# A change to a kernel

A Trainium2 kernel in Tile for eight cores. Each change is traced through the code before it is run; then its result is given, and at the end why.

## The inputs

From the reference program:

~~~python
kernel_name = 'mk_perceiver_d1_seqx_r4_036f2e'
~~~

The reference program's inputs, by name, type and shape, before any split over the cores:

~~~text
x: bfloat16 [1, 128, 512]
ctx_2048: bfloat16 [1, 12544, 512]
mask_BxSxS2_ff0: bfloat16 [1, 128, 12544]
L0_xattn_wq: bfloat16 [512, 512]
L0_xattn_bq: bfloat16 [512]
L0_xattn_wk: bfloat16 [512, 512]
L0_xattn_bk: bfloat16 [512]
L0_xattn_wv: bfloat16 [512, 512]
L0_xattn_bv: bfloat16 [512]
L0_xattn_wo: bfloat16 [512, 512]
L0_xattn_bo: bfloat16 [512]
L0_attn_Wq: bfloat16 [512, 256]
L0_attn_Wk: bfloat16 [512, 256]
L0_attn_Wkg1: bfloat16 [512, 16]
L0_attn_Wkg2: bfloat16 [16, 256]
L0_attn_bkg2: bfloat16 [256]
L0_attn_Wv: bfloat16 [512, 512]
L0_attn_Wg: bfloat16 [512, 512]
L0_attn_bg: bfloat16 [512]
L0_attn_Wo: bfloat16 [512, 512]
L0_ffn_gate_w: bfloat16 [16, 512]
L0_ffn_wg: bfloat16 [16, 512, 256]
L0_ffn_wu: bfloat16 [16, 512, 256]
L0_ffn_wd: bfloat16 [16, 256, 512]
~~~

## The kernel

This version passes the check below.

~~~python
from contextlib import ExitStack
import concourse.bass as bass
import concourse.tile as tile
from concourse import mybir
F32 = mybir.dt.float32
BF16 = mybir.dt.bfloat16
ALU = mybir.AluOpType
ACTF = mybir.ActivationFunctionType
AX = mybir.AxisListType
ENG = mybir.EngineType
MAGIC = 12582912.0
SHIFT = 50.0
NK = 1568
NT = 13
KT = [(i * 128, 128) for i in range(12)] + [(1536, 32)]
LEAD = 4
GROUPS = [list(range(8))]
A8 = ("core_a", "core_b", "hbm")
SET_EXPLN = "natural_log_exp_and_others"
SET_TANH = "exp_and_others"
def input_shard_spec():
    return {
        "ctx_2048": (None, A8, None),
        "mask_BxSxS2_ff0": (None, None, A8),
        "L0_attn_Wq": (None, A8),
        "L0_attn_Wk": (None, A8),
        "L0_attn_Wv": (None, A8),
        "L0_attn_Wg": (None, A8),
        "L0_attn_Wkg2": (None, A8),
        "L0_attn_bkg2": (A8,),
        "L0_attn_bg": (A8,),
        "L0_attn_Wo": (A8, None),
        "L0_ffn_wg": (A8, None, None),
        "L0_ffn_wu": (A8, None, None),
        "L0_ffn_wd": (A8, None, None),
    }
def kernel(tc: tile.TileContext, ins: dict, outs: list) -> None:
    nc = tc.nc
    V, S, P, G = nc.vector, nc.scalar, nc.tensor, nc.gpsimd
    SY = nc.sync
    out = outs[0]
    pid = nc.gpsimd.partition_id()
    pid_sp = nc.sync.partition_id()
    with ExitStack() as es:
        const = es.enter_context(tc.sbuf_pool(name="const", bufs=1))
        tmp = es.enter_context(tc.sbuf_pool(name="tmp", bufs=2))
        wk_ps = es.enter_context(tc.psum_pool(name="wkps", bufs=2))
        ats = ExitStack()
        s_pool = ats.enter_context(tc.psum_pool(name="sps", bufs=1))
        o_pool = ats.enter_context(tc.psum_pool(name="ops", bufs=1))
        es.enter_context(tc.manual_schedule(engines={ENG.PE, ENG.DVE, ENG.Activation, ENG.Pool, ENG.SP}))
        made = {}
        def ct(shape, dt, name):
            if name not in made:
                made[name] = const.tile(shape, dt, name=name)
            return made[name]
        def ps(shape, dt, tag="w"):
            pool = {"s": s_pool, "o": o_pool, "w": wk_ps}[tag[0]]
            return pool.tile(shape, dt, name="pt", tag=tag)
        x_bf = ct([128, 512], BF16, "x_bf")
        wn = {nm: ct([128, 4, 512], BF16, nm + "_n") for nm in ("wo",)}
        wT = {nm: ct([128, 4, 512], BF16, "T_" + nm) for nm in ("wq", "wv", "wo")}
        ctx = ins["ctx_2048"][0]
        mask = ins["mask_BxSxS2_ff0"][0]
        mkT = ct([128, 12, 128], BF16, "mkT")
        m_tail = ct([128, 4, 32], BF16, "m_tail")
        brow = ct([8, 128], BF16, "brow")
        cparts = []
        def load_w(eng, nm):
            eng.dma_start(wn[nm][:], ins["L0_xattn_" + nm].rearrange("(a p) c -> p a c", p=128))
        def load_ctxT(a, b, eng=SY):
            t = ct([128, 4, b - a], BF16, f"ctxT{a}")
            eng.dma_start_transpose(t[:], ctx[a:b, :])
            cparts.append((a, b, t))
        def cT(k0, n):
            for a, b, t in cparts:
                if a <= k0 < b:
                    return t[:, :, k0 - a : k0 - a + n]
        wkh = [ct([128, 4, 256], BF16, f"wkh{i}") for i in range(2)]
        wqh = [ct([128, 2, 512], BF16, f"wqh{i}") for i in range(2)]
        wqv = ins["L0_xattn_wq"].rearrange("(a p) c -> p a c", p=128)
        SY.dma_start(x_bf[:], ins["x"][0])
        load_ctxT(0, 256, S)
        SY.dma_start_transpose(wkh[0][:], ins["L0_xattn_wk"][0:256, :])
        SY.dma_start_transpose(wkh[1][:], ins["L0_xattn_wk"][256:512, :])
        S.dma_start(wqh[0][:], wqv[:, 0:2, :])
        S.preload_act_table_set(SET_EXPLN)
        S.dma_start(wqh[1][:], wqv[:, 2:4, :])
        S.dma_start(brow[0:4], ins["L0_xattn_bq"].rearrange("(a p) -> a p", p=128))
        S.dma_start(brow[4:8], ins["L0_xattn_bk"].rearrange("(a p) -> a p", p=128))
        bvo = ct([1, 512], BF16, "bvo")
        load_ctxT(256, 512)
        SY.dma_start_transpose(wT["wv"][:], ins["L0_xattn_wv"][:, :])
        bv_b = ct([128, 512], BF16, "bv_b")
        SY.dma_start(bvo[:], ins["L0_xattn_bv"][:].unsqueeze(0))
        SY.dma_start(bv_b[:], ins["L0_xattn_bv"][:].unsqueeze(0).to_broadcast([128, 512]))
        SY.dma_start_transpose(mkT[:], mask[:, 0:1536])
        load_ctxT(512, 1024)
        load_w(SY, "wo")
        SY.dma_start(m_tail[:], mask[:, 1536:NK].unsqueeze(1).to_broadcast([128, 4, 32]))
        load_ctxT(1024, NK)
        gqk = ct([128, 4, 2, 32], BF16, "gqk")
        SY.dma_start(gqk[:, :, 0, :], ins["L0_attn_Wq"].rearrange("(a p) c -> p a c", p=128))
        SY.dma_start(gqk[:, :, 1, :], ins["L0_attn_Wk"].rearrange("(a p) c -> p a c", p=128))
        gvg = ct([128, 4, 2, 64], BF16, "gvg")
        SY.dma_start(gvg[:, :, 0, :], ins["L0_attn_Wv"].rearrange("(a p) c -> p a c", p=128))
        SY.dma_start(gvg[:, :, 1, :], ins["L0_attn_Wg"].rearrange("(a p) c -> p a c", p=128))
        wkg1 = ct([128, 4, 16], BF16, "wkg1")
        SY.dma_start(wkg1[:], ins["L0_attn_Wkg1"].rearrange("(a p) c -> p a c", p=128))
        wkg2 = ct([16, 32], BF16, "wkg2")
        SY.dma_start(wkg2[:], ins["L0_attn_Wkg2"][:, :])
        bkg2 = ct([32, 1], BF16, "bkg2")
        SY.dma_start(bkg2[:], ins["L0_attn_bkg2"].rearrange("(p a) -> p a", a=1), allow_slow_non_contiguous=True)
        bg_c = ct([64, 1], BF16, "bg_c")
        SY.dma_start(bg_c[:], ins["L0_attn_bg"].rearrange("(p a) -> p a", a=1), allow_slow_non_contiguous=True)
        gwo = ct([64, 512], BF16, "gwo")
        SY.dma_start(gwo[:], ins["L0_attn_Wo"][:, :])
        gate_n = ct([16, 512], BF16, "gate_n")
        SY.dma_start(gate_n[:], ins["L0_ffn_gate_w"][:, :])
        ewg = ct([128, 2, 4, 256], BF16, "ewg")
        ewu = ct([128, 2, 4, 256], BF16, "ewu")
        ewd = ct([128, 2, 2, 512], BF16, "ewd")
        for e in range(2):
            SY.dma_start(ewg[:, e], ins["L0_ffn_wg"][e].rearrange("(a p) i -> p a i", p=128))
            SY.dma_start(ewu[:, e], ins["L0_ffn_wu"][e].rearrange("(a p) i -> p a i", p=128))
            SY.dma_start(ewd[:, e], ins["L0_ffn_wd"][e].rearrange("(a p) h -> p a h", p=128))
        xbs = ct([128, 2, 128], BF16, "xbs")
        for g in range(4):
            SY.dma_start(xbs[32 * g : 32 * g + 32, 1, :], ins["L0_xattn_bo"][g * 128 : (g + 1) * 128].unsqueeze(0).to_broadcast([32, 128]))
            for i in range(2):
                SY.dma_start(xbs[32 * g + 16 * i : 32 * g + 16 * i + 16, 0, :], ins["x"][0, bass.ds(pid_sp * 16, 16), g * 128 : (g + 1) * 128])
        ident = ct([128, 128], BF16, "ident")
        G.memset(ident[:], 1.0)
        G.affine_select(out=ident[:], in_=ident[:], compare_op=ALU.is_equal, fill=0.0, base=0, pattern=[[-1, 128]], channel_multiplier=1)
        identf = ct([128, 128], F32, "identf")
        G.tensor_copy(identf[:], ident[:])
        ones_r = ct([1, 128], BF16, "ones_r")
        G.memset(ones_r[:], 1.0)
        Vt = ct([128, 13, 16, 33], BF16, "Vt")
        G.memset(Vt[:, :, :, 32:33], 1.0)
        triu = ct([128, 128], BF16, "triu")
        G.memset(triu[:], 1.0)
        G.affine_select(out=triu[:], in_=triu[:], compare_op=ALU.is_ge, fill=0.0, base=0, pattern=[[1, 128]], channel_multiplier=-1)
        sel32 = ct([128, 32], BF16, "sel32")
        a16 = ct([128, 64], F32, "a16")
        amat = ct([128, 128], F32, "amat")
        mask4 = ct([128, 4], F32, "mask4")
        qsel = ct([128, 4, 16], F32, "qsel")
        stmp = ct([128, 64], BF16, "stmp")
        G.tensor_tensor(stmp[:], ident[:, 0:64], ident[:, 64:128], ALU.add)
        G.tensor_tensor(stmp[:, 0:32], stmp[:, 0:32], stmp[:, 32:64], ALU.add)
        for i in range(2):
            G.tensor_tensor(sel32[:, 16 * i : 16 * i + 16], stmp[:, 0:16], stmp[:, 16:32], ALU.add)
        G.tensor_tensor(a16[:], identf[:, 0:64], identf[:, 64:128], ALU.add)
        G.tensor_tensor(a16[:, 0:32], a16[:, 0:32], a16[:, 32:64], ALU.add)
        G.memset(mask4[:], 1.0)
        G.affine_select(out=mask4[:], in_=mask4[:], compare_op=ALU.is_ge, fill=0.0, base=0, pattern=[[-32, 4]], channel_multiplier=1)
        G.affine_select(out=mask4[:], in_=mask4[:], compare_op=ALU.is_ge, fill=0.0, base=31, pattern=[[32, 4]], channel_multiplier=-1)
        G.tensor_tensor(qsel[:], a16[:, 0:16].unsqueeze(1).to_broadcast([128, 4, 16]), mask4[:].unsqueeze(2).to_broadcast([128, 4, 16]), ALU.mult)
        G.tensor_copy(amat[:].rearrange("p (b t) -> p b t", t=16), a16[:, 0:16].unsqueeze(1).to_broadcast([128, 8, 16]))
        def absmax(dst, src):
            V.tensor_reduce(out=dst, in_=src, axis=AX.X, op=ALU.max, apply_absolute_value=True)
        def scale_inv(s, inv):
            V.tensor_scalar(s, s, 1.0 / 127.0, 1e-8, ALU.mult, ALU.max)
            V.reciprocal(inv, s)
        def quant2(dst, t, eng=None):
            (eng or V).tensor_scalar(dst, t, MAGIC, 127.0, ALU.subtract, ALU.min)
        def evac_clip(dst, src):
            V.tensor_scalar(dst, src, -127.0, None, ALU.max)
        KTt = ct([128, 4, NK], BF16, "KTt")
        em = ct([128, 13, 128], BF16, "em")
        bcol = ct([128, 8], F32, "bcol")
        def stage_em(g):
            if g < 3:
                S.activation(em[:, 4 * g : 4 * g + 4, :], mkT[:, 4 * g : 4 * g + 4, :], ACTF.Exp)
            else:
                pm = ps([128, 128], BF16)
                P.transpose(pm[:], m_tail[:].rearrange("p g k -> p (g k)"), ident[:])
                S.activation(em[:, 12, :], pm[:], ACTF.Exp)
        def mm_K(t, gs=range(4), pt=None, tag="w"):
            k0, n = KT[t]
            if pt is None:
                pt = ps([128, 4, 128], F32, tag)
            for g in gs:
                for kc in range(4):
                    P.matmul(pt[:, g, :n], wkh[g // 2][:, kc, (g % 2) * 128 : (g % 2) * 128 + 128], cT(k0, n)[:, kc, :], start=(kc == 0), stop=(kc == 3))
            return pt
        def ev_K(t, pt, eng=None):
            k0, n = KT[t]
            if eng is S:
                for g in range(4):
                    S.activation(KTt[:, g, k0 : k0 + n], pt[:, g, :n], ACTF.Identity, bias=bcol[:, 4 + g : 5 + g])
                return
            V.tensor_tensor(KTt[:, :, k0 : k0 + n], pt[:, :, :n], bcol[:, 4:8].unsqueeze(2).to_broadcast([128, 4, n]), ALU.add)
        def mm_V(t, kcs=range(4), pt=None, tag="w"):
            k0, n = KT[t]
            if pt is None:
                pt = ps([128, 16, 32], F32, tag)
            for kc in kcs:
                P.matmul(pt[:n].rearrange("p h d -> p (h d)"), cT(k0, n)[:, kc, :], wT["wv"][:, kc, :], start=(kc == 0), stop=(kc == 3))
            return pt
        def ev_V(t, pt, eng=None):
            k0, n = KT[t]
            if eng is S:
                S.copy(Vt[:n, t, :, 0:32], pt[:n])
                G.tensor_tensor(Vt[:n, t, :, 0:32], Vt[:n, t, :, 0:32], bv_b[:n].rearrange("p (h d) -> p h d", d=32), ALU.add)
            else:
                V.tensor_tensor(Vt[:n, t, :, 0:32], pt[:n], bv_b[:n].rearrange("p (h d) -> p h d", d=32), ALU.add)
        mbad = ct([128, 4], F32, "mbad")
        msum = ct([128, 4], F32, "msum")
        mmax = ct([128, 512], BF16, "mmax")
        mcl = ct([128, 4, 512], BF16, "mcl")
        def mask_gap(c):
            src, n = (mkT[:, 4 * c : 4 * c + 4, :].rearrange("p a q -> p (a q)"), 512) if c < 3 else (m_tail[:, 0, :], 32)
            V.tensor_scalar(mcl[:, c, :n], src, -40.0, -250.0, ALU.min, ALU.max)
            S.activation(mcl[:, c, :n], mcl[:, c, :n], ACTF.Square, bias=145.0, accum_out=msum[:, c : c + 1])
        def mask_max():
            mv3 = mkT[:].rearrange("p (c a) q -> p c (a q)", c=3)
            V.tensor_tensor(mmax[:], mv3[:, 0], mv3[:, 1], ALU.max)
            V.tensor_tensor(mmax[:], mmax[:], mv3[:, 2], ALU.max)
            V.tensor_tensor(mmax[:, :32], mmax[:, :32], m_tail[:, 0, :], ALU.max)
            V.tensor_reduce(out=mbad[:, 0:1], in_=mmax[:], axis=AX.X, op=ALU.max)
        pt = ps([128, 128], F32, "o0")
        for _ in range(32):
            P.matmul(pt[:], ident[:], ident[:], start=True, stop=True)
        sw_o = ct([128, 4], F32, "sw_o")
        iw_o = ct([128, 4], F32, "iw_o")
        wot = ct([128, 4, 512], F32, "wot")
        woz = ct([128, 4, 512], BF16, "woz")
        sw_q = ct([128, 4], F32, "sw_q")
        iw_q = ct([128, 4], F32, "iw_q")
        wqt = ct([128, 4, 512], F32, "wqt")
        wqz = ct([128, 4, 512], BF16, "wqz")
        xqT = ct([128, 4, 128], BF16, "xqT")
        sxb = ct([128, 128], F32, "sxb")
        xn = ct([128, 512], F32, "xn")
        xq = ct([128, 512], BF16, "xq")
        sx = ct([128, 1], F32, "sx")
        ix = ct([128, 1], F32, "ix")
        def wq_scale(a, eng):
            if eng is S:
                S.activation(wqt[:, a, :], wqh[a // 2][:, a % 2, :], ACTF.Copy, scale=iw_q[:, a : a + 1], bias=MAGIC)
            else:
                G.tensor_scalar(wqt[:, a, :], wqh[a // 2][:, a % 2, :], iw_q[:, a : a + 1], MAGIC, ALU.mult, ALU.add)
        def wq_trans(a, tag):
            pt = ps([128, 4, 128], BF16, tag)
            for kc in range(4):
                P.transpose(pt[:, kc, :], wqz[:, a, kc * 128 : (kc + 1) * 128], ident[:])
            return pt
        pK0 = mm_K(0, range(2), None, "s0")
        pK1 = mm_K(1, range(2), None, "s2")
        pb = ps([128, 8], BF16, "s1")
        mm_K(0, range(2, 4), pK0)
        P.transpose(pb[:], brow[:], ident[:8, :8])
        mm_K(1, range(2, 4), pK1)
        st = ct([128, 6], F32, "lnst")
        V.bn_stats(st[:], x_bf[:])
        mv = ct([128, 2], F32, "lnmv")
        V.bn_aggr(mv[:], st[:])
        rs = ct([128, 3], F32, "lnrs")
        S.activation(rs[:, 0:1], mv[:, 1:2], ACTF.Ln, bias=1e-5)
        S.activation(rs[:, 1:2], rs[:, 0:1], ACTF.Exp, scale=-0.5)
        V.tensor_scalar(xn[:], x_bf[:], mv[:, 0:1], None, ALU.subtract)
        absmax(sx[:], xn[:])
        V.tensor_scalar(rs[:, 2:3], rs[:, 1:2], 1e8, None, ALU.mult)
        V.reciprocal(ix[:], sx[:])
        V.tensor_scalar(sx[:], sx[:], rs[:, 1:2], 1.0 / 127.0, ALU.mult, ALU.mult)
        V.tensor_scalar(ix[:], ix[:], 127.0, rs[:, 2:3], ALU.mult, ALU.min)
        V.tensor_scalar(xn[:], xn[:], ix[:], MAGIC, ALU.mult, ALU.add)
        quant2(xq[:], xn[:])
        V.tensor_scalar(sx[:], sx[:], 1e-8, None, ALU.max)
        S.copy(bcol[:], pb[:])
        ev_K(0, pK0, S)
        px = ps([128, 4, 128], BF16, "s3")
        for a in range(4):
            P.transpose(px[:, a, :], xq[:, a * 128 : (a + 1) * 128], ident[:])
        evac_clip(xqT[:], px[:])
        psx = ps([128, 128], F32, "o0")
        P.matmul(psx[:], sx[:].to_broadcast([128, 128]), identf[:], start=True, stop=True)
        ev_K(1, pK1, S)
        S.copy(sxb[:], psx[:])
        absmax(sw_q[:, 0:1], wqh[0][:, 0, :])
        absmax(sw_q[:, 1:2], wqh[0][:, 1, :])
        scale_inv(sw_q[:, 0:2], iw_q[:, 0:2])
        absmax(sw_q[:, 2:3], wqh[1][:, 0, :])
        absmax(sw_q[:, 3:4], wqh[1][:, 1, :])
        scale_inv(sw_q[:, 2:4], iw_q[:, 2:4])
        pK2 = mm_K(2)
        pK3 = mm_K(3)
        wq_scale(0, S)
        wq_scale(1, S)
        wq_scale(2, G)
        wq_scale(3, S)
        for a in range(4):
            quant2(wqz[:, a, :], wqt[:, a, :])
        ev_K(2, pK2, S)
        stage_em(0)
        pV0 = mm_V(0, [0], None, "o0")
        T = [wq_trans(0, "s1")]
        mm_V(0, [1], pV0)
        T.append(wq_trans(1, "s3"))
        mm_V(0, [2, 3], pV0)
        T.append(wq_trans(2, "s0"))
        T.append(wq_trans(3, "s2"))
        pV1 = mm_V(1, [0, 1], None, "o1")
        qf = ct([128, 4, 128], F32, "qf")
        QT = ct([128, 4, 128], BF16, "QT")
        for a in range(4):
            evac_clip(wT["wq"][:, :, a * 128 : (a + 1) * 128], T[a][:])
        for g, tag in enumerate(("s1", "s3", "s0", "s2")):
            pq = ps([128, 128], F32, tag)
            for kc in range(4):
                P.matmul(pq[:], wT["wq"][:, kc, g * 128 : (g + 1) * 128], xqT[:, kc, :], start=(kc == 0), stop=(kc == 3))
            V.scalar_tensor_tensor(qf[:, g, :], pq[:], sw_q[:, g : g + 1], sxb[:], ALU.mult, ALU.mult)
            S.activation(QT[:, g, :], qf[:, g, :], ACTF.Identity, bias=bcol[:, g : g + 1])
        mm_V(1, [2, 3], pV1)
        ev_K(3, pK3)
        ev_V(0, pV0)
        ev_V(1, pV1)
        scale = float(1.0 / (32.0 ** 0.5))
        o_ps = [o_pool.tile([128, 264], F32, name=f"o_ps{i}", tag=f"o{i}") for i in range(2)]
        prs = [ct([128, 4, 4, 128], BF16, f"pr{i}") for i in range(2)]
        VB = ct([128, 4, 4, 33], BF16, "VB")
        G.tensor_copy(VB[:, :, :, 32], mask4[:].unsqueeze(1).to_broadcast([128, 4, 4]))
        def stage_PV(t):
            k0, n = KT[t]
            pr = prs[t % 2]
            for j in range(4):
                for g in range(4):
                    h = 4 * g + j
                    P.matmul(
                        o_ps[h // 8][:, (h % 8) * 33 : (h % 8) * 33 + 33],
                        pr[:, j, g, :],
                        Vt[:, t, h, :],
                        start=(t == 0 and j == 0 and g % 2 == 0),
                        stop=False,
                        skip_group_check=True,
                    )
        def tail_PV():
            for j in range(4):
                for b in range(2):
                    P.matmul(
                        o_ps[b][:].rearrange("p (g j d) -> p g j d", g=2, j=4)[:, :, j, :],
                        prT[:, j, :],
                        VB[:, j, 2 * b : 2 * b + 2, :],
                        start=False,
                        stop=(j == 3),
                        skip_group_check=True,
                    )
        def wo_inv(a):
            scale_inv(sw_o[:, a : a + 2], iw_o[:, a : a + 2])
        def wo_q1(a):
            G.tensor_scalar(wot[:, a, :], wn["wo"][:, a, :], iw_o[:, a : a + 1], MAGIC, ALU.mult, ALU.add)
        def wo_q2(a):
            quant2(woz[:, a, :], wot[:, a, :])
        def wo_q3(a):
            V.tensor_scalar(woz[:, a, :], woz[:, a, :], -127.0, None, ALU.max)
            SY.dma_start_transpose(wT["wo"][:, :, a * 128 : (a + 1) * 128], woz[:, a, :])
        prT = ct([128, 4, 128], BF16, "prT")
        swoq = ct([128, 128], F32, "swoq")
        xbq = ct([128, 128], F32, "xbq")
        gateT = ct([128, 4, 18], BF16, "gateT")
        wkg = ct([128, 4, 32], BF16, "wkg")
        wkg1T = ct([16, 512], BF16, "wkg1T")
        def fill_misc1():
            pt = wk_ps.tile([128, 128], F32, name="pt", tag="w")
            for g in range(4):
                P.matmul(pt[32 * g : 32 * g + 32, :], sw_o[:, g : g + 1].to_broadcast([128, 32]), identf[:], start=True, stop=True, tile_position=(0, 32 * g))
            return pt
        def fill_misc2():
            pt = ps([128, 4, 16], BF16)
            for a in range(4):
                P.transpose(pt[:, a, :], gate_n[:, a * 128 : (a + 1) * 128], ident[:16, :16])
            S.copy(gateT[:, :, 0:16], pt[:])
            G.tensor_copy(gateT[:, :, 16:18], gateT[:, :, bass.ds(pid * 2, 2)])
        def fill_misc4():
            pt = ps([16, 4, 128], BF16)
            for a in range(4):
                P.transpose(pt[:, a, :], wkg1[:, a, :], ident[:])
            S.copy(wkg1T[:], pt[:].rearrange("p a c -> p (a c)"))
        def fill_misc3():
            pt = ps([128, 4, 32], F32)
            for a in range(4):
                P.matmul(pt[:, a, :], wkg1T[:, a * 128 : (a + 1) * 128], wkg2[:], start=True, stop=True)
            S.copy(wkg[:], pt[:])
        bkc = ct([32, 1], F32, "bkc")
        bgc = ct([64, 1], F32, "bgc")
        onesc = ct([128, 1], F32, "onesc")
        G.memset(onesc[:], 1.0)
        ones64 = ct([64, 1], BF16, "ones64")
        G.memset(ones64[:], 1.0 / 64)
        mvv = ct([128, 4], F32, "mvv")
        mask4s = ct([128, 4], F32, "mask4s")
        G.tensor_scalar(mask4s[:], mask4[:], 1.0 / 127.0, None, ALU.mult)
        def fill_small1():
            G.tensor_copy(bkc[:], bkg2[:])
            G.tensor_copy(bgc[:], bg_c[:])
            V.tensor_reduce(out=mvv[:], in_=gvg[:, :, 0, :], axis=AX.X, op=ALU.add)
            G.tensor_scalar(mvv[:], mvv[:], 1.0 / 64, None, ALU.mult)
        def fill_small2():
            G.tensor_tensor(gvg[:, :, 0, :], gvg[:, :, 0, :], mvv[:].unsqueeze(2).to_broadcast([128, 4, 64]), ALU.subtract)
        def wo_abs(a):
            absmax(sw_o[:, a : a + 1], wn["wo"][:, a, :])
        fillers = {
            0: lambda: (stage_em(1), wo_abs(0)),
            1: lambda: (wo_abs(1), wo_inv(0), wo_q1(0)),
            2: lambda: (wo_abs(2), wo_q1(1), stage_em(2)),
            3: lambda: wo_abs(3),
            4: lambda: (wo_inv(2), wo_q1(2), wo_q2(0)),
            5: lambda: (wo_q2(1), wo_q3(0)),
            6: lambda: (wo_q1(3), wo_q2(2), wo_q3(1)),
            7: lambda: (wo_q2(3), wo_q3(2)),
            8: lambda: (wo_q3(3), fill_small1()),
            9: lambda: stage_em(3),
            10: lambda: (fill_small2(), G.tensor_tensor(xbq[:], xbs[:, 0, :], xbs[:, 1, :], ALU.add)),
        }
        flat = []
        def add_tile(u):
            k0, n = KT[u]
            box = {}
            def piece_K(g):
                if g == 0:
                    box["K"] = ps([128, 4, 128], F32)
                for kc in range(4):
                    P.matmul(box["K"][:, g, :n], wkh[g // 2][:, kc, (g % 2) * 128 : (g % 2) * 128 + 128], cT(k0, n)[:, kc, :], start=(kc == 0), stop=(kc == 3))
                if g == 3:
                    return lambda: ev_K(u, box["K"])
            def piece_V(kc):
                if kc == 0:
                    box["V"] = ps([128, 16, 32], F32)
                P.matmul(box["V"][:n].rearrange("p h d -> p (h d)"), cT(k0, n)[:, kc, :], wT["wv"][:, kc, :], start=(kc == 0), stop=(kc == 3))
                if kc == 3:
                    ev_V(u, box["V"])
            def piece_VB():
                pv = ps([128, 4, 32], F32)
                for g in range(4):
                    P.matmul(pv[32 * g : 32 * g + 32].rearrange("p j d -> p (j d)"), ones_r[:, 0:32], bvo[:, g * 128 : (g + 1) * 128], start=True, stop=False, tile_position=(0, 32 * g), skip_group_check=True)
                for kc in range(4):
                    for g in range(4):
                        P.matmul(pv[32 * g : 32 * g + 32].rearrange("p j d -> p (j d)"), cT(k0, n)[:, kc, :], wT["wv"][:, kc, g * 128 : (g + 1) * 128], start=False, stop=(kc == 3), tile_position=(0, 32 * g), skip_group_check=True)
                V.tensor_tensor(VB[:, :, :, 0:32], pv[:].unsqueeze(2).to_broadcast([128, 4, 4, 32]), mask4[:].unsqueeze(1).unsqueeze(3).to_broadcast([128, 4, 4, 32]), ALU.mult)
            pK = [lambda g=g: piece_K(g) for g in range(4)]
            pV = [piece_VB] if u == NT - 1 else [lambda k=k: piece_V(k) for k in range(4)]
            return pK, pV
        flat += add_tile(2)[1] + add_tile(3)[1]
        for u in range(LEAD, 11):
            pK, pV = add_tile(u)
            flat += pK + pV
        (K11, V11), (K12, V12) = add_tile(11), add_tile(12)
        flat += K11 + K12 + V12 + V11
        n_loop = NT - 1
        total = len(flat)
        for t in range(n_loop):
            k0, n = KT[t]
            pr = prs[t % 2]
            sps = [s_pool.tile([128, 4, 128], F32, name="pt", tag=f"s{j}") for j in range(4)]
            for g in range(4):
                for j in range(4):
                    P.matmul(sps[j][:, g, :], KTt[32 * j : 32 * j + 32, g, k0 : k0 + n], QT[32 * j : 32 * j + 32, g, :], start=True, stop=True)
            def ex(j):
                S.activation(pr[:, j], sps[j][:], ACTF.Exp, bias=-SHIFT, scale=scale)
            def mul(j):
                (G if j == 0 or (j == 1 and t in (2, 4, 6, 8)) else V).tensor_tensor(pr[:, j], pr[:, j], em[:, t, :].unsqueeze(1).to_broadcast([n, 4, 128]), ALU.mult)
            cnt = 9 if t == 0 else 4 if t == 11 else ((total - 13) * t) // 10 - ((total - 13) * (t - 1)) // 10
            done = {"i": 0}
            def run(upto):
                while done["i"] < (cnt if t == 11 else cnt * upto // 4) and flat:
                    f = flat.pop(0)()
                    done["i"] += 1
                    if f:
                        f()
            ex(0)
            run(1)
            ex(1)
            mul(0)
            run(2)
            ex(2)
            mul(1)
            run(3)
            if t >= 1:
                stage_PV(t - 1)
            ex(3)
            mul(2)
            run(4)
            mul(3)
            if t in fillers:
                fillers[t]()
        k0, n = KT[NT - 1]
        sps = [s_pool.tile([128, 128], F32, name="pt", tag=f"s{j}") for j in range(4)]
        for g in range(4):
            for j in range(4):
                P.matmul(sps[j][32 * g : 32 * g + 32, :], KTt[32 * j : 32 * j + 32, g, k0 : k0 + n], QT[32 * j : 32 * j + 32, g, :], start=True, stop=True, tile_position=(32 * j, 32 * g), skip_group_check=True)
        for j in range(4):
            S.activation(prT[:, j, :], sps[j][:], ACTF.Exp, bias=-SHIFT, scale=scale)
        for b in range(2):
            V.tensor_tensor(prT[:, 2 * b : 2 * b + 2], prT[:, 2 * b : 2 * b + 2], em[:, 12, :].unsqueeze(1).to_broadcast([128, 2, 128]), ALU.mult)
        stage_PV(NT - 2)
        wtile = wk_ps.tile([128, 128], F32, name="pt", tag="w")
        for _ in range(4):
            P.matmul(wtile[:], ident[:], ident[:], start=True, stop=True, skip_group_check=True)
        tail_PV()
        for _ in range(10):
            P.matmul(wtile[:], ident[:], ident[:], start=True, stop=True, skip_group_check=True)
        o_sb = ct([128, 528], BF16, "o_sb")
        S.activation(o_sb[:, 0:264], o_ps[0][:], ACTF.Copy, bias=1e-30)
        V.tensor_scalar(o_sb[:, 264:528], o_ps[1][:], 1e-30, None, ALU.add)
        ats.close()
        tps = es.enter_context(tc.psum_pool(name="tps", bufs=5))
        def ps(shape, dt):
            return tps.tile(shape, dt, name="pt", tag="t")
        wt = {}
        def warm(n):
            if not wt:
                wt["t"] = tps.tile([128, 128], F32, name="pt", tag="wt", bufs=1)
            for _ in range(n):
                P.matmul(wt["t"][:], ident[:], ident[:], start=True, stop=True, skip_group_check=True)
        psw = fill_misc1()
        def a2a(dst, src):
            with tc.collective(replica_groups=GROUPS, shared_outs=[dst[:]], sems=1) as cc:
                inc = cc.remote_dma_broadcast_einops(dst[:], src[:], remote_sem=cc.sems[0], rearrange="R (S t) f -> S (R t) f", sizes={"S": 8})
                cc.wait_inc(cc.sems[0], inc, acquire=[dst[:]])
        def gather(dst, src):
            with tc.collective(replica_groups=GROUPS, shared_outs=[dst[:]], sems=1) as cc:
                inc = cc.remote_dma_broadcast_einops(dst[:], src[:], remote_sem=cc.sems[0], repeat="R p f -> S p R f")
                cc.wait_inc(cc.sems[0], inc, acquire=[dst[:]])
        def quad_sum(rx, n):
            pt = ps([128, n], F32)
            for g in range(4):
                P.matmul(pt[32 * g : 32 * g + 32, :], sel32[:], rx[:, g * n : (g + 1) * n], start=True, stop=True, tile_position=(0, 32 * g))
            return pt
        def tail(safe):
            o_rx = ct([128, 528], BF16, "o_rx")
            a2a(o_rx, o_sb)
            if safe is None:
                S.copy(swoq[:], psw[:])
                fill_misc2()
                fill_misc4()
                for c in range(4):
                    mask_gap(c)
            po = quad_sum(o_rx, 132)
            warm(15)
            po = po[:].rearrange("p (h d) -> p h d", d=33)
            rl = ct([128, 4], F32, "rl")
            oo = ct([128, 128], F32, "oo")
            V.reciprocal(rl[:], po[:, :, 32])
            V.tensor_tensor(oo[:].rearrange("p (h d) -> p h d", d=32), po[:, :, 0:32], rl[:].unsqueeze(2).to_broadcast([128, 4, 32]), ALU.mult)
            so = ct([128, 1], F32, "so")
            io = ct([128, 1], F32, "io")
            so4 = ct([128, 4], F32, "so4")
            absmax(so[:], oo[:])
            V.scalar_tensor_tensor(so4[:], so[:].to_broadcast([128, 4]), 127e-8, mask4s[:], ALU.max, ALU.mult)
            pt = ps([128, 4], F32)
            P.matmul(pt[:], amat[:], so4[:], start=True, stop=True)
            warm(13)
            V.tensor_reduce(out=so[:], in_=pt[:], axis=AX.X, op=ALU.max)
            V.reciprocal(io[:], so[:])
            V.tensor_scalar(oo[:], oo[:], io[:], MAGIC, ALU.mult, ALU.add)
            oq = ct([128, 128], BF16, "oq")
            quant2(oq[:], oo[:])
            oqT = ct([128, 128], BF16, "oqT")
            pt = ps([128, 128], BF16)
            P.transpose(pt[:], oq[:], ident[:])
            evac_clip(oqT[:], pt[:])
            if safe is None:
                fill_misc3()
            else:
                warm(4)
            pt = ps([128, 128], F32)
            for kc in range(4):
                for g in range(4):
                    P.matmul(pt[32 * g : 32 * g + 32, :], oqT[:, 32 * kc : 32 * kc + 32], wT["wo"][:, kc, g * 128 : (g + 1) * 128], start=(kc == 0), stop=(kc == 3), tile_position=(0, 32 * g), skip_group_check=True)
            x1 = ct([128, 128], F32, "x1")
            V.scalar_tensor_tensor(x1[:], pt[:], so[:], swoq[:], ALU.mult, ALU.mult)
            V.tensor_tensor(x1[:], x1[:], xbq[:], ALU.add)
            def ln_gather(src, nm):
                st = ct([128, 6], F32, nm + "st")
                V.bn_stats(st[:], src[:])
                st4 = ct([128, 4, 6], F32, nm + "st4")
                V.tensor_tensor(st4[:], mask4[:].unsqueeze(2).to_broadcast([128, 4, 6]), st[:].unsqueeze(1).to_broadcast([128, 4, 6]), ALU.mult)
                warm(18)
                pt = ps([128, 24], F32)
                P.matmul(pt[:], amat[:], st4[:].rearrange("p g s -> p (g s)"), start=True, stop=True)
                mv = ct([128, 2], F32, nm + "mv")
                V.bn_aggr(mv[:], pt[:])
                rs = ct([128, 1], F32, nm + "rs")
                S.activation(rs[:], mv[:, 1:2], ACTF.Ln, bias=1e-5)
                S.activation(rs[:], rs[:], ACTF.Exp, scale=-0.5)
                nrm = ct([128, 128], BF16, nm + "n")
                warm(15)
                V.tensor_scalar(nrm[:], src[:], mv[:, 0:1], rs[:], ALU.subtract, ALU.mult)
                pt = ps([128, 4, 32], BF16)
                P.transpose(pt[:].rearrange("p g u -> p (g u)"), nrm[:], ident[:])
                if nm == "n2":
                    S.preload_act_table_set(SET_TANH)
                w = 66 if nm == "n2" else 64
                snd = ct([128, w], BF16, nm + "s")
                if nm == "n2" and safe is None:
                    G.tensor_copy(snd[:, 64:66], fl[:].to_broadcast([128, 2]))
                V.tensor_copy(snd[:, 0:64].rearrange("p (g t) -> p g t", t=16), pt[:, :, 0:16])
                warm(18)
                rcv = ct([128, 8, w], BF16, nm + "r")
                gather(rcv, snd)
                return rcv[:, :, 0:64].rearrange("p r (g t) -> p g r t", g=4)
            nT = ln_gather(x1, "n1")
            if safe is None:
                mask_max()
                bad = ct([128, 4], F32, "bad")
                bad2 = ct([128, 4], F32, "bad2")
                fl = ct([128, 1], BF16, "fl")
                G.tensor_scalar(bad[:], rl[:], 1e-36, None, ALU.is_ge)
                G.tensor_scalar(bad2[:], rl[:], 1e24, None, ALU.is_le)
                G.tensor_tensor(bad[:], bad[:], bad2[:], ALU.mult)
                G.tensor_scalar(bad[:], bad[:], -1.0, 1.0, ALU.mult, ALU.add)
                G.tensor_tensor(bad[:, 0:2], bad[:, 0:2], bad[:, 2:4], ALU.add)
                G.tensor_scalar(mbad[:, 0:1], mbad[:, 0:1], 1.0, None, ALU.is_gt)
                G.tensor_scalar(mbad[:, 1:2], msum[:, 3:4], 32 * 11025.0, None, ALU.is_lt)
                G.tensor_scalar(msum[:, 0:3], msum[:, 0:3], 512 * 11025.0, None, ALU.is_lt)
                for c in range(3):
                    G.tensor_tensor(mbad[:, 0:1], mbad[:, 0:1], msum[:, c : c + 1], ALU.add)
                G.tensor_tensor(mbad[:, 0:1], mbad[:, 0:1], mbad[:, 1:2], ALU.add)
                G.tensor_tensor(bad[:, 0:1], bad[:, 0:1], mbad[:, 0:1], ALU.add)
                G.tensor_tensor(fl[:], bad[:, 0:1], bad[:, 1:2], ALU.add)
            pz = ps([32, 128], F32)
            for kc in range(4):
                P.matmul(pz[:], wkg[:, kc, :], nT[:, kc], start=(kc == 0), stop=(kc == 3))
            pg = ps([64, 128], F32)
            pv = ps([64, 128], F32)
            pqk = ps([32, 2, 128], F32)
            for dst, w, i in ((pg, gvg, 1), (pqk, gqk, 1), (pqk, gqk, 0), (pv, gvg, 0)):
                for kc in range(4):
                    P.matmul(dst[:, i, :] if dst is pqk else dst[:], w[:, kc, i, :], nT[:, kc], start=(kc == 0), stop=(kc == 3))
            az = ct([32, 128], F32, "az")
            zm = ct([32, 128], F32, "zm")
            gg = ct([64, 128], F32, "gg")
            sg = ct([64, 128], F32, "sg")
            S.activation(az[:], pz[:], ACTF.Abs, bias=bkc[:])
            V.tensor_scalar(zm[:], pz[:], bkc[:], 0.0, ALU.add, ALU.min)
            V.tensor_scalar(gg[:], pg[:], bgc[:], None, ALU.add)
            S.activation(az[:], az[:], ACTF.Exp, scale=-1.0)
            S.activation(az[:], az[:], ACTF.Ln, bias=1.0)
            S.activation(sg[:], gg[:], ACTF.Exp, scale=-1.0)
            gkc = ct([32, 128], F32, "gkc")
            V.tensor_tensor_scan(gkc[:], zm[:], az[:], 0.0, ALU.add, ALU.subtract)
            ep = ct([32, 128], F32, "ep")
            en = ct([32, 128], F32, "en")
            S.activation(en[:], gkc[:], ACTF.Exp, scale=-1.0 / 16)
            V.tensor_scalar(sg[:], sg[:], 3e38, None, ALU.min)
            S.activation(ep[:], gkc[:], ACTF.Exp, scale=1.0 / 16)
            vT = ct([64, 128], BF16, "vT")
            V.tensor_copy(vT[:], pv[:])
            qd = ct([32, 128], BF16, "qd")
            kd = ct([32, 128], BF16, "kd")
            V.scalar_tensor_tensor(kd[:], pqk[:, 1, :], 0.125, en[:], ALU.mult, ALU.mult)
            V.tensor_tensor(qd[:], pqk[:, 0, :], ep[:], ALU.mult)
            warm(6)
            pt = ps([128, 64], BF16)
            P.transpose(pt[:], vT[:], ident[:64, :64])
            vv = ct([128, 64], BF16, "vv")
            S.copy(vv[:], pt[:])
            S.activation(sg[:], sg[:], ACTF.Ln, bias=1.0)
            S.activation(sg[:], sg[:], ACTF.Exp, scale=-1.0)
            warm(5)
            pa = ps([128, 128], F32)
            P.matmul(pa[:], kd[:], qd[:], start=True, stop=True)
            AT = ct([128, 128], BF16, "AT")
            V.tensor_tensor(AT[:], pa[:], triu[:], ALU.mult)
            V.tensor_tensor(sg[:], sg[:], gg[:], ALU.mult)
            warm(5)
            pot = ps([64, 128], F32)
            P.matmul(pot[:], vv[:], AT[:], start=True, stop=True)
            pot2 = ps([64, 128], F32)
            P.matmul(pot2[:], vv[:], AT[:], start=True, stop=True)
            ogT = ct([64, 128], BF16, "ogT")
            V.tensor_tensor(ogT[:], pot[:], sg[:], ALU.mult)
            sq = ct([64, 128], BF16, "sq")
            va = ct([128, 1], F32, "va")
            S.activation(sq[:], pot2[:], ACTF.Square)
            warm(4)
            px = [ps([128, 256], F32) for _ in range(2)]
            pvar = ps([128, 1], F32)
            P.matmul(pvar[:], sq[:], ones64[:], start=True, stop=True)
            for i in range(2):
                P.matmul(px[i][:], ogT[:], gwo[:, i * 256 : (i + 1) * 256], start=True, stop=True)
            S.activation(va[:], pvar[:], ACTF.Ln, bias=1e-5)
            S.activation(va[:], va[:], ACTF.Exp, scale=-0.5)
            g_sb = ct([128, 512], BF16, "g_sb")
            S.activation(g_sb[:, 0:256], px[0][:], ACTF.Copy, scale=va[:])
            V.tensor_scalar(g_sb[:, 256:512], px[1][:], va[:], None, ALU.mult)
            g_rx = ct([128, 512], BF16, "g_rx")
            a2a(g_rx, g_sb)
            warm(18)
            pt = quad_sum(g_rx, 128)
            x2 = ct([128, 128], F32, "x2")
            V.tensor_tensor(x2[:], pt[:], x1[:], ALU.add)
            mT = ln_gather(x2, "n2")
            fli = None
            if safe is None:
                fl1 = ct([128, 1], F32, "fl1")
                V.tensor_reduce(out=fl1[:], in_=made["n2r"][:, :, 64], axis=AX.X, op=ALU.max)
                pf = wk_ps.tile([1, 1], F32, name="pt", tag="w")
                fli = ct([1, 1], mybir.dt.int32, "fli")
            pgu = [[ps([128, 2, 128], F32) for _ in range(2)] for _ in range(2)]
            def mm_gu(e, parts=(0, 1)):
                for i in parts:
                    wt = (ewg, ewu)[i]
                    for hf in range(2):
                        for kc in range(4):
                            P.matmul(pgu[e][i][:, hf, :], wt[:, e, kc, hf * 128 : (hf + 1) * 128], mT[:, kc], start=(kc == 0), stop=(kc == 3))
            plg = ps([18, 128], F32)
            for kc in range(4):
                P.matmul(plg[:], gateT[:, kc, :], mT[:, kc], start=(kc == 0), stop=(kc == 3))
            lgT = ct([18, 128], F32, "lgT")
            S.copy(lgT[:], plg[:])
            mm_gu(0, (0,))
            lg = wk_ps.tile([128, 18], F32, name="pt", tag="w")
            P.transpose(lg[:], lgT[:], identf[:18, :18])
            mm_gu(0, (1,))
            mm_gu(1)
            th = ct([128, 2, 2, 128], F32, "th")
            aT = ct([128, 2, 2, 128], BF16, "aT")
            m8 = ct([128, 8], F32, "m8")
            nm1 = ct([128, 1], F32, "nm1")
            exg = ct([128, 18], F32, "exg")
            e2 = ct([128, 1], F32, "e2")
            zs = ct([128, 1], F32, "zs")
            den = ct([128, 1], F32, "den")
            cw = ct([128, 2], F32, "cw")
            S.activation(th[:, 0], pgu[0][0][:], ACTF.Tanh, scale=0.5)
            V.max(m8[:], lg[:, 0:16])
            V.tensor_scalar(nm1[:], m8[:, 0:1], -1.0, None, ALU.mult)
            V.scalar_tensor_tensor(th[:, 0], th[:, 0], 1.0, pgu[0][0][:], ALU.add, ALU.mult)
            S.activation(e2[:], m8[:, 1:2], ACTF.Exp, bias=nm1[:])
            S.activation(exg[:, 16:18], lg[:, 16:18], ACTF.Exp, bias=nm1[:])
            S.activation(exg[:, 0:16], lg[:, 0:16], ACTF.Exp, bias=nm1[:], accum_out=zs[:])
            V.scalar_tensor_tensor(aT[:, 0], th[:, 0], 0.5, pgu[0][1][:], ALU.mult, ALU.mult)
            V.scalar_tensor_tensor(cw[:], lg[:, 16:18], m8[:, 1:2], exg[:, 16:18], ALU.is_ge, ALU.mult)
            V.tensor_scalar(den[:], zs[:], 1e-20, 1.0, ALU.mult, ALU.add)
            S.activation(th[:, 1], pgu[1][0][:], ACTF.Tanh, scale=0.5)
            py = [[ps([128, 256], F32) for _ in range(2)] for _ in range(2)]
            y_sb = [ct([128, 512], BF16, f"y_sb{e}") for e in range(2)]
            def mm_y(e):
                for i in range(2):
                    for hf in range(2):
                        P.matmul(py[e][i][:], aT[:, e, hf, :], ewd[:, e, hf, i * 256 : (i + 1) * 256], start=(hf == 0), stop=(hf == 1))
            mm_y(0)
            if safe is None:
                P.matmul(pf[:], fl1[:], onesc[:], start=True, stop=True)
            V.tensor_tensor(den[:], den[:], e2[:], ALU.add)
            V.scalar_tensor_tensor(th[:, 1], th[:, 1], 1.0, pgu[1][0][:], ALU.add, ALU.mult)
            V.reciprocal(den[:], den[:])
            V.scalar_tensor_tensor(aT[:, 1], th[:, 1], 0.5, pgu[1][1][:], ALU.mult, ALU.mult)
            V.tensor_scalar(cw[:], cw[:], den[:], None, ALU.mult)
            warm(2)
            mm_y(1)
            for e in range(2):
                S.activation(y_sb[e][:, 0:256], py[e][0][:], ACTF.Copy, scale=cw[:, e : e + 1])
                V.tensor_scalar(y_sb[e][:, 256:512], py[e][1][:], cw[:, e : e + 1], None, ALU.mult)
            if safe is None:
                V.tensor_scalar(fli[:], pf[:], 1.0, None, ALU.min)
            y_rx = [ct([128, 512], BF16, f"y_rx{e}") for e in range(2)]
            pr = [ps([16, 256], F32) for _ in range(2)]
            for g in range(4):
                P.matmul(pr[g // 2][:, (g % 2) * 128 : (g % 2) * 128 + 128], qsel[:, g, :], x2[:], start=(g % 2 == 0), stop=False, skip_group_check=True)
            warm(2)
            with tc.collective(replica_groups=GROUPS, shared_outs=[y[:] for y in y_rx], sems=2) as cc:
                incs = [cc.remote_dma_broadcast_einops(y_rx[e][:], y_sb[e][:], remote_sem=cc.sems[e], rearrange="R (S t) f -> S (R t) f", sizes={"S": 8}) for e in range(2)]
                for e in range(2):
                    cc.wait_inc(cc.sems[e], incs[e], acquire=[y_rx[e][:]])
            for e in range(2):
                for i in range(2):
                    P.matmul(pr[i][:], sel32[:, 0:16], y_rx[e][:, i * 256 : (i + 1) * 256], start=False, stop=(e == 1), skip_group_check=True)
            r16 = ct([16, 512], BF16, "r16")
            V.tensor_copy(r16[:, 0:256], pr[0][:])
            S.copy(r16[:, 256:512], pr[1][:])
            res = ct([128, 512], BF16, "res")
            with tc.collective(replica_groups=GROUPS, shared_outs=[res[:]], sems=1) as cc:
                inc = cc.remote_dma_broadcast_einops(res[:], r16[:], remote_sem=cc.sems[0], repeat="R t f -> S (R t) f")
                cc.wait_inc(cc.sems[0], inc, acquire=[res[:]])
            SY.dma_start(out[0], res[:])
            return fli
        fli = tail(None)
        flag = nc.values_load(fli[0:1, 0:1], min_val=0, max_val=1)
        with tc.If(flag > 0):
            mask_n = ct([128, NK], BF16, "mask_n")
            SY.dma_start(mask_n[:], mask[:, :])
            sc = ct([128, 512], F32, "sc")
            pn = ct([128, 512], BF16, "pn")
            pT = ct([128, 4, 128], BF16, "pT")
            cm = ct([128, 16, 4], F32, "cm")
            spans = [(0, 512), (512, 512), (1024, 512), (1536, 32)]
            def score(h, k0, n):
                g, j = h // 4, h % 4
                pt = ps([128, 512], F32)
                P.matmul(pt[:, :n], QT[32 * j : 32 * j + 32, g, :], KTt[32 * j : 32 * j + 32, g, k0 : k0 + n], start=True, stop=True)
                V.scalar_tensor_tensor(sc[:, :n], pt[:, :n], scale, mask_n[:, k0 : k0 + n], ALU.mult, ALU.add)
            for h in range(16):
                for i, (k0, n) in enumerate(spans):
                    score(h, k0, n)
                    V.tensor_reduce(out=cm[:, h, i : i + 1], in_=sc[:, :n], axis=AX.X, op=ALU.max)
            mx = ct([128, 16], F32, "mx")
            V.tensor_reduce(out=mx[:], in_=cm[:], axis=AX.X, op=ALU.max)
            mxr = ct([128, 8, 16], F32, "mxr")
            gather(mxr, mx)
            V.tensor_reduce(out=mx[:], in_=mxr[:].rearrange("p r h -> p h r"), axis=AX.X, op=ALU.max)
            for h in range(16):
                po = ps([128, 33], F32)
                for i, (k0, n) in enumerate(spans):
                    score(h, k0, n)
                    V.tensor_scalar(sc[:, :n], sc[:, :n], mx[:, h : h + 1], None, ALU.subtract)
                    if n == 32:
                        S.activation(pn[:, 0:128].rearrange("p (g k) -> p g k", k=32), sc[:, :n].unsqueeze(1).to_broadcast([128, 4, n]), ACTF.Exp)
                    else:
                        S.activation(pn[:, :n], sc[:, :n], ACTF.Exp)
                    pt = ps([128, 4, 128], BF16)
                    for c in range((n + 127) // 128):
                        P.transpose(pt[:, c, :], pn[:, c * 128 : c * 128 + 128], ident[:])
                        V.tensor_copy(pT[:, c, :], pt[:, c, :])
                        t = k0 // 128 + c
                        vh = Vt[:, t, h, :] if t < NT - 1 else VB[:, h % 4, h // 4, :]
                        P.matmul(po[:], pT[:, c, :], vh, start=(t == 0), stop=(t == NT - 1))
                V.tensor_copy(o_sb[:, h * 33 : h * 33 + 33], po[:])
            tail(True)
~~~

## The check

Each version is built for the chip and then run in the instruction-level simulator with its race detector on. The run must end, and the outputs must be finite and agree with the reference within bounds. A version can fail by a data race, a semaphore race, a deadlock, NaN or inf, wrong values, a read of memory that it has not written, or a refusal by the build. The simulator fills memory that was never written with NaN and refuses most reads of bytes that still belong to an earlier tile. Tile gives a tile its slot at its first write; tiles of one tag take their slots in the order in which the code first writes them, while other ready work may be reordered; a deadlock over slots is found when the kernel is built.

## Change 1, to the kernel above

~~~diff
--- before.py
+++ after.py
@@ -76,20 +76,22 @@
             for a, b, t in cparts:
                 if a <= k0 < b:
                     return t[:, :, k0 - a : k0 - a + n]
-        wkh = [ct([128, 4, 256], BF16, f"wkh{i}") for i in range(2)]
+        wkh = [ct([128, 2, 512], BF16, f"wkh{i}") for i in range(2)]
         wqh = [ct([128, 2, 512], BF16, f"wqh{i}") for i in range(2)]
+        wkv = ins["L0_xattn_wk"].rearrange("(a p) c -> p a c", p=128)
         wqv = ins["L0_xattn_wq"].rearrange("(a p) c -> p a c", p=128)
         SY.dma_start(x_bf[:], ins["x"][0])
-        load_ctxT(0, 256, S)
-        SY.dma_start_transpose(wkh[0][:], ins["L0_xattn_wk"][0:256, :])
-        SY.dma_start_transpose(wkh[1][:], ins["L0_xattn_wk"][256:512, :])
+        S.dma_start(wkh[0][:], wkv[:, 0:2, :])
+        load_ctxT(0, 256)
+        S.dma_start(wkh[1][:], wkv[:, 2:4, :])
         S.dma_start(wqh[0][:], wqv[:, 0:2, :])
+        S.dma_start(wqh[1][:], wqv[:, 2:4, :])
         S.preload_act_table_set(SET_EXPLN)
-        S.dma_start(wqh[1][:], wqv[:, 2:4, :])
-        S.dma_start(brow[0:4], ins["L0_xattn_bq"].rearrange("(a p) -> a p", p=128))
-        S.dma_start(brow[4:8], ins["L0_xattn_bk"].rearrange("(a p) -> a p", p=128))
+        load_ctxT(256, 512)
+        SY.dma_start(brow[0:4], ins["L0_xattn_bq"].rearrange("(a p) -> a p", p=128))
+        SY.dma_start(brow[4:8], ins["L0_xattn_bk"].rearrange("(a p) -> a p", p=128))
         bvo = ct([1, 512], BF16, "bvo")
-        load_ctxT(256, 512)
+        wkT = [ct([128, 4, 128], BF16, f"wkT{i}") for i in range(4)]
         SY.dma_start_transpose(wT["wv"][:], ins["L0_xattn_wv"][:, :])
         bv_b = ct([128, 512], BF16, "bv_b")
         SY.dma_start(bvo[:], ins["L0_xattn_bv"][:].unsqueeze(0))
@@ -183,7 +185,7 @@
                 pt = ps([128, 4, 128], F32, tag)
             for g in gs:
                 for kc in range(4):
-                    P.matmul(pt[:, g, :n], wkh[g // 2][:, kc, (g % 2) * 128 : (g % 2) * 128 + 128], cT(k0, n)[:, kc, :], start=(kc == 0), stop=(kc == 3))
+                    P.matmul(pt[:, g, :n], wkT[g][:, kc, :], cT(k0, n)[:, kc, :], start=(kc == 0), stop=(kc == 3))
             return pt
         def ev_K(t, pt, eng=None):
             k0, n = KT[t]
@@ -247,12 +249,11 @@
             for kc in range(4):
                 P.transpose(pt[:, kc, :], wqz[:, a, kc * 128 : (kc + 1) * 128], ident[:])
             return pt
-        pK0 = mm_K(0, range(2), None, "s0")
-        pK1 = mm_K(1, range(2), None, "s2")
-        pb = ps([128, 8], BF16, "s1")
-        mm_K(0, range(2, 4), pK0)
-        P.transpose(pb[:], brow[:], ident[:8, :8])
-        mm_K(1, range(2, 4), pK1)
+        def wk_trans(a, tag):
+            pt = ps([128, 4, 128], BF16, tag)
+            for kc in range(4):
+                P.transpose(pt[:, kc, :], wkh[a // 2][:, a % 2, kc * 128 : (kc + 1) * 128], ident[:])
+            return pt
         st = ct([128, 6], F32, "lnst")
         V.bn_stats(st[:], x_bf[:])
         mv = ct([128, 2], F32, "lnmv")
@@ -260,6 +261,19 @@
         rs = ct([128, 3], F32, "lnrs")
         S.activation(rs[:, 0:1], mv[:, 1:2], ACTF.Ln, bias=1e-5)
         S.activation(rs[:, 1:2], rs[:, 0:1], ACTF.Exp, scale=-0.5)
+        for a, tag in ((0, "o1"), (1, "w")):
+            S.copy(wkT[a][:], wk_trans(a, tag)[:])
+        pK0 = mm_K(0, [0], None, "s0")
+        pK1 = mm_K(1, [0], None, "s2")
+        for a, tag in ((2, "w"), (3, "s1")):
+            S.copy(wkT[a][:], wk_trans(a, tag)[:])
+        for g in range(1, 4):
+            mm_K(0, [g], pK0)
+            if g < 3:
+                mm_K(1, [g], pK1)
+        pb = ps([128, 8], BF16, "s3")
+        P.transpose(pb[:], brow[:], ident[:8, :8])
+        mm_K(1, [3], pK1)
         V.tensor_scalar(xn[:], x_bf[:], mv[:, 0:1], None, ALU.subtract)
         absmax(sx[:], xn[:])
         V.tensor_scalar(rs[:, 2:3], rs[:, 1:2], 1e8, None, ALU.mult)
@@ -422,7 +436,7 @@
                 if g == 0:
                     box["K"] = ps([128, 4, 128], F32)
                 for kc in range(4):
-                    P.matmul(box["K"][:, g, :n], wkh[g // 2][:, kc, (g % 2) * 128 : (g % 2) * 128 + 128], cT(k0, n)[:, kc, :], start=(kc == 0), stop=(kc == 3))
+                    P.matmul(box["K"][:, g, :n], wkT[g][:, kc, :], cT(k0, n)[:, kc, :], start=(kc == 0), stop=(kc == 3))
                 if g == 3:
                     return lambda: ev_K(u, box["K"])
             def piece_V(kc):
~~~

### Trace

1. The hunks in order.
 - Loads: `wkh[i]` becomes `[128, 2, 512]`, filled by plain DMAs from `wkv` on the S queue. `load_ctxT(0, 256)` moves from S to SY and `load_ctxT(256, 512)` moves up. `wqh[1]` goes before the table preload, and the two `brow` loads move to SY. Four new SBUF tiles `wkT0..3` of `[128, 4, 128]` are named.
 - `mm_K`: the stationary operand is now `wkT[g][:, kc, :]`.
 - `wk_trans` is added, and the old pK0/pK1/pb block is removed.
 - New block after the LN `Exp`: transposes into tags o1, w, w, s1, S copies into `wkT`, pK0 in s0, pK1 in s2, pb now in s3.
 - `piece_K`: same operand change as `mm_K`.

2. Load shapes. `wkv` is `(a p) c -> p a c`, so `wkv[:, 0:2, :]` is `[128, 2, 512]`, 2048 bytes a partition, which equals `wkh[0]`; `wkv[:, 2:4, :]` fills `wkh[1]`. No dtype cast enters: the old loads used the 2-byte transpose into the same BF16 tile from the same input. Legal for an S-issued DMA.

3. Is the operand the same matrix? The old `wkh[g // 2][c, kc, (g % 2) * 128 + r]` held wk[128g + r, 128kc + c].
 - New, `wkh[a // 2][p, a % 2, x]` holds wk[128a + p, x], since `wkh[a//2]` starts at chunk 2(a//2).
 - `P.transpose(pt[:, kc, :], wkh[a // 2][:, a % 2, kc * 128 : (kc + 1) * 128], ident[:])` gives pt[c, kc, r] = wk[128a + r, 128kc + c].
 - For a=0, kc=0: wk[r, c]. For a=2, kc=1: `wkh[1]` chunk 0, wk[256+r, 128+c]. For a=3, kc=3: wk[384+r, 384+c].
 - With g=a the operand equals the old one element by element. A bf16 transpose against identity and an S copy through fp32 back to bf16 lose nothing.

4. Context parts. `cparts` receives (0,256) then (256,512), then the two later ranges, and `cT` looks up by range. Tiles 0 and 1 read `ctxT0`; tiles 2 and 3 read `ctxT256`. Could transposing DMAs now overlap on two streams? The Trainium skill's page on DMA warns that transposes on different streams in flight together corrupt both. `load_ctxT(0, 256)` was the only transpose given to S, and it now takes the default `eng=SY`; every printed transpose, the later `wo_q3` one included, sits on SY. The danger shrinks to a single stream.

5. Who writes each `wkT` before its first read?
 - Trip a=0 ("o1"): `S.copy(wkT[0][:], ...)`; a=1 ("w"): `wkT[1]`.
 - `mm_K(0, [0], None, "s0")` and `mm_K(1, [0], None, "s2")` read only `wkT[0]`.
 - Then a=2 and a=3 are copied, before the loop `for g in range(1, 4)` reads `wkT[1]`, `wkT[2]`, `wkT[3]`.
 - `mm_K(0)` gets g=0, then 1, 2, 3. `mm_K(1)` gets 0, then 1, 2 through `if g < 3`, then `mm_K(1, [3], pK1)`. All four groups of both tiles are written once.
 - The copies are tracked tile accesses, so the PE read waits for the S write. The calls in `mm_K(2)`, `mm_K(3)` and `piece_K` follow.

6. PSUM accumulation. Each group g of pK0 runs kc 0..3 with start at kc=0 and finishes before another group of that bank opens. The skill's PSUM page says a first matmul clears the bits of its whole bank but not the data, so finished group 0 survives the start of group 1. pK1 is in another slot, hence another bank. Transposes from `wk_trans` each fill 128 contiguous bf16 elements, even runs on 4-byte boundaries, which that page says land correctly.

7. Slots. The w pool has two slots, and s0..s3 and o0, o1 one each, eight banks.
 - o0: the 32 warming matmuls, then `psx`, then pV0, as before.
 - o1: `wk_trans(0)`, released by the copy into `wkT[0]`; next pV1, far later.
 - w: `wk_trans(1)`, `wk_trans(2)` take both slots; pK2 and pK3 follow and wait on copies of `wkT[1]` and `wkT[2]`, which precede them on S.
 - s1: `wk_trans(3)`, then `wq_trans(0, "s1")`.
 - s3: pb, then px. px's first PE write needs `S.copy(bcol[:], pb[:])`, which comes earlier in the code. Does that copy wait on anything behind px? Next step.

8. Cycle check with in-order engines.
 - S: Ln, Exp, copy 0, 1, 2, 3, `S.copy(bcol)`, `ev_K(0, pK0, S)`, `ev_K(1, pK1, S)`.
 - PE: trans 0, trans 1, pK0 g0, pK1 g0, trans 2, trans 3, remaining groups, pb, pK1 g3, px, psx.
 - V: bn_stats, bn_aggr, then xn onward, none waiting on PE before `evac_clip(xqT[:], px[:])`.
 - Ln waits on bn_aggr, which waits only on `x_bf`. PE's pK0 g0 waits on copy 0, which waits on trans 0 and Exp. `S.copy(bcol)` waits on pb, which is before px on PE. `ev_K(0)` waits on pK0 g3, before pb. px waits on xq from V and on the bcol copy. Every edge points backward in code order, so no ring forms.

9. `brow` and bias. Rows 0:4 come from bq and 4:8 from bk, now on SY, into disjoint partitions; pb's transpose reads all eight after both writes. `bcol` columns 0..3 serve q and 4..7 serve k as before; the PSUM tag of pb changed.

10. S queue neighbours. The four plain loads issue before `S.preload_act_table_set(SET_EXPLN)`; only the order changed. The added S copies are of the same form as `S.copy(bcol[:], pb[:])` already under that table set. All read PSUM and write SBUF, which the ScalarE may do.

11. Names and space. `wkT0..3` collide with no key in `made` (`T_wv`, `wkg1T` differ). `wkh` stays 2 × 2048 bytes; `wkT` adds 4 × 1024 = 4096. The tiles sum to about 176 KiB of the roughly 208 KiB usable per partition on the skill's SBUF page (among them Vt 13728, KTt and ctxT 12544 each, wqt and wot 8192 each, T_* 12288, expert weights 12288), leaving tens of KiB. No remaining line indexes `wkh` in the old layout: only `wk_trans` reads it. The fallback branch reads KTt, not the weights.

12. Weighing. No fault emerged. The riskiest new access is px taking slot s3 behind pb, closed by `S.copy(bcol[:], pb[:])` standing ahead of px's transposes with nothing behind it; second is the `wkT` layout, closed by the index arithmetic of step 3. The forecast is a pass.

Verdict before the run: it passes the check (chance of passing: 91 in 100).

### Result

The version passed the check.

## Why change 1 passed

A near version read memory that it had not written, or went out of bounds:

~~~text
concourse.bass_interp.WorkerFailure: Worker process crashed during simulation: 1 (exit code 1), 2 (exit code 1), 3 (exit code 1), 4 (exit code 1), 5 (exit code 1), 6 (exit code 1), 7 (exit code 1), 8 (exit code 1)
Worker 1 raised RuntimeError: Attempt to read data for sbuf tensor wkT0_140 (id: 21) accessed memory that's uninitialized
(The other workers' errors are in this exception's `raised`, and on stderr.)
~~~

From that version to this one:

~~~diff
--- before.py
+++ after.py
@@ -255,8 +255,17 @@
                 P.transpose(pt[:, kc, :], wkh[a // 2][:, a % 2, kc * 128 : (kc + 1) * 128], ident[:])
             return pt
-        pk = [wk_trans(0, "o1"), wk_trans(1, "w")]
+        st = ct([128, 6], F32, "lnst")
+        V.bn_stats(st[:], x_bf[:])
+        mv = ct([128, 2], F32, "lnmv")
+        V.bn_aggr(mv[:], st[:])
+        rs = ct([128, 3], F32, "lnrs")
+        S.activation(rs[:, 0:1], mv[:, 1:2], ACTF.Ln, bias=1e-5)
+        S.activation(rs[:, 1:2], rs[:, 0:1], ACTF.Exp, scale=-0.5)
+        for a, tag in ((0, "o1"), (1, "w")):
+            S.copy(wkT[a][:], wk_trans(a, tag)[:])
         pK0 = mm_K(0, [0], None, "s0")
         pK1 = mm_K(1, [0], None, "s2")
-        pk += [wk_trans(2, "w"), wk_trans(3, "s1")]
+        for a, tag in ((2, "w"), (3, "s1")):
+            S.copy(wkT[a][:], wk_trans(a, tag)[:])
         for g in range(1, 4):
             mm_K(0, [g], pK0)
@@ -266,13 +275,4 @@
         P.transpose(pb[:], brow[:], ident[:8, :8])
         mm_K(1, [3], pK1)
-        st = ct([128, 6], F32, "lnst")
-        V.bn_stats(st[:], x_bf[:])
-        mv = ct([128, 2], F32, "lnmv")
-        V.bn_aggr(mv[:], st[:])
-        rs = ct([128, 3], F32, "lnrs")
-        S.activation(rs[:, 0:1], mv[:, 1:2], ACTF.Ln, bias=1e-5)
-        S.activation(rs[:, 1:2], rs[:, 0:1], ACTF.Exp, scale=-0.5)
-        for a in range(4):
-            S.copy(wkT[a][:], pk[a][:])
         V.tensor_scalar(xn[:], x_bf[:], mv[:, 0:1], None, ALU.subtract)
         absmax(sx[:], xn[:])
~~~

The easiest place to break is the first read of `wkT[0]`. `mm_K(0, [0], None, "s0")` takes `wkT[g][:, kc, :]` as stationary operand, and no DMA fills `wkT`: its only writer is `S.copy(wkT[a][:], wk_trans(a, tag)[:])`. The line that keeps this right is that copy, run for a=0 and a=1 before the first `mm_K` and for a=2 and a=3 before `for g in range(1, 4)`. The dependency on a tile is tracked from what the code has already issued, so a matmul issued after the copy waits for it.

The near version issued two `wk_trans` calls into `pk`, then group 0 of pK0 and pK1, then the other two `wk_trans` calls and the remaining pK0 and pK1 groups, and only after the LN statistics `S.copy(wkT[a][:], pk[a][:])`. The matmuls therefore had no earlier writer to wait for. Its message fits exactly: a read of `wkT0_140` that is uninitialized, the first `wkT` tile any matmul takes. The message names the tile but not the instruction; the reader is likely `mm_K(0, [0], ...)`.

The deciding rule is in the code, with the message confirming it: the copy that fills a tile must be issued before the read. Whether the chip would read stale bytes in the near version is not run.

The trace in hindsight. The forecast was right. Step 5 decided it, by placing each copy before the groups that read it. Step 12 ranks "px taking slot s3 behind pb" first and the `wkT` layout second; the near version's message shows that the riskier place was the copy order of step 5.

Step 10, "only the order changed", is false: S gains the two `wkh` loads and loses `load_ctxT(0, 256)` and both `brow` loads. Step 11, "The fallback branch reads KTt, not the weights", is false: `tail(True)` reads `wT["wo"]`, `gvg` and the expert weights, though not `wkh`. Neither touches the outcome.

The pass settles the slot ring of step 8 at the build and the layout of step 3 in the simulator.

To carry over. When a change puts an on-chip transpose and copy in place of a DMA that filled an operand, check that each copy into the new tile is issued in the code before the first matmul that reads it.
